# A change to a kernel

A Trainium2 kernel in raw Bass. Each change is traced through the code before it is run; then its result is given, and at the end why.

## The inputs

From the reference program:

~~~python
kernel_name = 'mk_prb_d1_jaxref_r8_05ca56'
~~~

The reference program's inputs, by name, type and shape:

~~~text
L0_attn_x: float32 [16, 256, 128]
L0_attn_conv_w: float32 [128, 1, 4]
L0_attn_conv_b: float32 [128]
L0_attn_W_r: float32 [128, 128]
L0_attn_b_r: float32 [128]
L0_attn_W_i: float32 [128, 128]
L0_attn_b_i: float32 [128]
L0_attn_log_a: float32 [128]
L0_attn_W_out: float32 [128, 128]
L0_attn_gamma: float32 [128]
L0_ffn_Wr: float32 [128, 8]
L0_ffn_W1: float32 [8, 128, 512]
L0_ffn_W2: float32 [8, 512, 128]
~~~

## The kernel

This version passes the check below.

~~~python
from contextlib import ExitStack
import concourse.bass as bass
from concourse import mybir
F32 = mybir.dt.float32
I32 = mybir.dt.int32
F16 = mybir.dt.float16
BF16 = mybir.dt.bfloat16
F32R = mybir.dt.float32r
ALU = mybir.AluOpType
ACT = mybir.ActivationFunctionType
AX_X = mybir.AxisListType.X
P = 128
B, L, D = 16, 256, 128
T = B * L
E, F = 8, 512
CAP = T // E
C = 4
J = T // C // P
NT = C * J
TC = T // C
SC = TC // L
HC = TC // 2
KF = F // P
WW = F + KF * D
NW = 4
ST = CAP // P
NS = E * ST
TAPS = 4
Q = P // C
NB = TC // Q
PARTS = 3
PART_STEP = 2.0 ** 11
LN_EPS = 1e-5
RMS_EPS = 1e-6
LOGA_FLOOR = -20.0
WR_T, WI_T, WO_T = 0, D, 2 * D
ROUTER = 3 * D
CONV_W = ROUTER + E
CONV_B, BIAS_R, BIAS_I, LOG_A = (CONV_W + TAPS + i for i in range(4))
NPAR = LOG_A + 1
def rglru_moe_kernel(nc, x, params, gamma, weights, xn_rows, out):
    x_rows = x.rearrange("b l d -> (b l) d")
    out_rows = out.rearrange("b l d -> (b l) d")
    def chunk_rows(dram, c):
        return dram[c * TC:(c + 1) * TC, :].rearrange("(p j) d -> p (j d)", p=P)
    with ExitStack() as ctx:
        def sb(name, shape, dt=F32):
            return ctx.enter_context(nc.sbuf_tensor(name, shape, dt))
        def psum(name):
            return ctx.enter_context(nc.psum_tensor(name, [P, 512], F32))
        def sem(name):
            return ctx.enter_context(nc.semaphore(name))
        par = sb("par", [P, NPAR])
        gam = sb("gam", [P, D])
        w_raw = sb("w_raw", [P, NW, WW])
        w_hi = sb("w_hi", [P, 2, F], F32R)
        w_lo = sb("w_lo", [P, 2, F], F32R)
        x_tok = sb("x_tok", [P, NT * D])
        xn_tok = sb("xn_tok", [P, NT * D])
        xnT = sb("xnT", [P, T])
        xc = sb("xc", [P, T])
        dec = sb("dec", [P, T])
        inp = sb("inp", [P, T])
        sca = sb("sca", [P, T])
        h_sb = sb("h_sb", [P, KF * CAP])
        xg_hi = sb("xg_hi", [P, CAP], F32R)
        xg_lo = sb("xg_lo", [P, CAP], F32R)
        ident = sb("ident", [P, P])
        same_q = sb("same_q", [P, P], BF16)
        below = sb("below", [P, P], BF16)
        earlier_q = sb("earlier_q", [P, P], BF16)
        ones = sb("ones", [P, P], BF16)
        diag = sb("diag", [P, TAPS, P])
        iota_tok = sb("iota_tok", [P, NB])
        chunk_of = sb("chunk_of", [P, 1])
        tok_id = sb("tok_id", [P, NB], F16)
        ecap = sb("ecap", [P, E])
        emask = sb("emask", [P, NB, E])
        bmask = sb("bmask", [P, E, NB])
        eps = sb("eps", [P, 3])
        quarter = eps[:, 2:3]
        stats = sb("stats", [P, NT, 6])
        mv = sb("mv", [P, NT, 2])
        std = sb("std", [P, NT])
        rstd = sb("rstd", [P, NT])
        nmr = sb("nmr", [P, NT])
        half_b = sb("half_b", [P, 2])
        lna = sb("lna", [P, 8])
        top = sb("top", [P, NB])
        eq = sb("eq", [P, NB, E])
        nth = sb("nth", [P, NB, E])
        shifted = sb("shifted", [P, NB, E])
        onehot = sb("onehot", [P, E, NB], BF16)
        in_row = sb("in_row", [P, E])
        in_row16 = sb("in_row16", [P, E], BF16)
        blocks = sb("blocks", [P, E, NB])
        picked = sb("picked", [P, E, NB])
        first = sb("first", [P, NB])
        rank = sb("rank", [P, NB])
        keep = sb("keep", [P, NB])
        slot = sb("slot", [P, NB])
        over = sb("over", [P, NB])
        dslot = sb("dslot", [P, NB])
        small = sb("small", [P, 8, E])
        slot_i = sb("slot_i", [P, NB], I32)
        hi_i = sb("hi_i", [P, NB], I32)
        lo_i = sb("lo_i", [P, NB], I32)
        lo16 = sb("lo16", [P, NB], F16)
        hi16 = sb("hi16", [P, NB], F16)
        hi_eq = sb("hi_eq", [P, NS, NB], F16)
        hi_val = sb("hi_val", [P, NS, NB], F16)
        prob = sb("prob", [P, NB])
        part = sb("part", [P, PARTS, NB], F16)
        rest = sb("rest", [P, PARTS, NB])
        idx = sb("idx", [P, NS], I32)
        p_slot = sb("p_slot", [P, NS])
        p_sum = sb("p_sum", [P, NS])
        sq = sb("sq", [P, D])
        ssq = sb("ssq", [P, NT])
        rms = sb("rms", [P, NT])
        lgT = dec[:, TC:2 * TC]
        low_eq = sb("low_eq", [P, P, NB], F16)
        hi_part = xn_tok[:, 0:NB * PARTS * NS // 2].bitcast(F16).rearrange("p (k s b) -> p k s b", k=PARTS, s=NS)
        values = inp[:, 2 * TC:4 * TC].bitcast(F16).rearrange("p (v b) -> p v b", b=NB)
        hs = xnT
        gathered = x_tok
        attn = xn_tok
        tp = [psum("tp0"), psum("tp1")]
        gate = [psum("gate0"), psum("gate1")]
        hid = [psum("hid0"), psum("hid1")]
        two = ctx.enter_context(nc.psum_tensor("two", [P, 2 * HC], F32))
        yb, tb = two[:, 0:HC], two[:, HC:2 * HC]
        in_block = yb[:, 0:E * NB]
        before = tb[:, 0:E * NB]
        totals = tb[:, E * NB:E * NB + E]
        table = yb[:, 0:NS]
        p_table = yb[:, NS:NS + PARTS * NS]
        obank = gate
        hbank = [hid[0], hid[1], tp[1]]
        ybank = [tb, yb]
        def tile_of(e, s):
            if e == E - 1 and s < len(hbank):
                return hbank[s][:, 0:D]
            return ybank[e % 2][:, s * D:(s + 1) * D]
        x_in = [sem(f"x_in{c}") for c in range(C)]
        par_in = sem("par_in")
        gam_in = sem("gam_in")
        w_in = [sem(f"w_in{e}") for e in range(E)]
        w_hi_done = sem("w_hi_done")
        w_lo_done = sem("w_lo_done")
        xg_lo_done = sem("xg_lo_done")
        x_out = sem("x_out")
        xn_out = sem("xn_out")
        consts = sem("consts")
        fill = sem("fill")
        stat_done = sem("stat_done")
        aggr_done = sem("aggr_done")
        std_done = sem("std_done")
        rstd_done = sem("rstd_done")
        norm_done = sem("norm_done")
        tp_done = sem("tp_done")
        xnT_done = sem("xnT_done")
        logits_done = sem("logits_done")
        psum_clear = sem("psum_clear")
        valued = sem("valued")
        chunked = sem("chunked")
        nmr_done = sem("nmr_done")
        norm_act = sem("norm_act")
        norm_pool = sem("norm_pool")
        diag_done = sem("diag_done")
        conv_mm = sem("conv_mm")
        route = sem("route")
        onehot_done = sem("onehot_done")
        row_done = sem("row_done")
        in_block_done = sem("in_block_done")
        before_done = sem("before_done")
        shift_done = sem("shift_done")
        exp_done = sem("exp_done")
        hi_done = sem("hi_done")
        low_done = sem("low_done")
        table_done = sem("table_done")
        idx_done = sem("idx_done")
        parts_done = sem("parts_done")
        hi_part_done = sem("hi_part_done")
        p_table_done = sem("p_table_done")
        p_slot_done = sem("p_slot_done")
        coef = sem("coef")
        lna_act = sem("lna_act")
        conv_done = sem("conv_done")
        conv_dve = sem("conv_dve")
        conv_pool = sem("conv_pool")
        tap_done = sem("tap_done")
        gate_mm = sem("gate_mm")
        gate_free = sem("gate_free")
        tanh_r = sem("tanh_r")
        tanh_i = sem("tanh_i")
        decay_done = sem("decay_done")
        square_done = sem("square_done")
        clip_done = sem("clip_done")
        scale_done = sem("scale_done")
        gated_done = sem("gated_done")
        input_done = sem("input_done")
        scan_done = sem("scan_done")
        o_mm = sem("o_mm")
        ssq_done = sem("ssq_done")
        rms_std = sem("rms_std")
        rms_done = sem("rms_done")
        attn_done = sem("attn_done")
        gather_in = [sem(f"gather_in{e}") for e in range(E)]
        xg_tp = sem("xg_tp")
        xg_done = sem("xg_done")
        h_mm = sem("h_mm")
        h_done = sem("h_done")
        y_mm = sem("y_mm")
        y_done = sem("y_done")
        scattered = sem("scattered")
        attn_out = sem("attn_out")
        block = ctx.enter_context(nc.Block())
        DVE_TILES = [(0,)] * (C - 1) + [(0, 1, 4, 5)]
        ACT_TILES = [(1, 4, 5)] * (C - 1) + [(2, 6)]
        POOL_TILES = [(2, 3, 6, 7)] * (C - 1) + [(3, 7)]
        def normalised(eng, c, half):
            for done, tiles in ((norm_done, DVE_TILES), (norm_act, ACT_TILES), (norm_pool, POOL_TILES)):
                eng.wait_ge(done, sum(len(js) for js in tiles[:c]) + sum(j < 4 * (half + 1) for j in tiles[c]))
        @block.sync
        def _(sp):
            for c in range(C):
                sp.dma_start(x_tok[:, c * J * D:(c + 1) * J * D], chunk_rows(x_rows, c)).then_inc(x_in[c], 16)
            for c in range(C):
                normalised(sp, c, 1)
                sp.dma_start(chunk_rows(xn_rows, c), xn_tok[:, c * J * D:(c + 1) * J * D]).then_inc(xn_out, 16)
                sp.wait_ge(x_in[c], 16)
                sp.dma_start(chunk_rows(out_rows, c), x_tok[:, c * J * D:(c + 1) * J * D]).then_inc(x_out, 16)
            for e in range(E):
                if e >= NW:
                    sp.wait_ge(y_mm, e - NW + 1)
                sp.dma_start(w_raw[:, e % NW, :], weights[:, e * WW:(e + 1) * WW]).then_inc(w_in[e], 16)
        EARLY_CONSTS = 3 + 1 + 4
        CONSTS = EARLY_CONSTS + 3
        POOL_CONV, PE_CONV = 2, 2
        GATE_ORDER = (0, 2, 1, 3)
        def gate_count(c):
            return 4 * GATE_ORDER.index(c)
        def convolved(eng, c, half):
            if c < POOL_CONV:
                eng.wait_ge(conv_pool, (TAPS - 1) * (c + 1))
            elif 2 * c < 2 * POOL_CONV + PE_CONV:
                eng.wait_ge(conv_done, 2 * (c - POOL_CONV) + half + 1)
            else:
                eng.wait_ge(conv_dve, TAPS)
        PE_AT = {}
        PE_AFTER = {0: "g3", 3: "p0 p1", 4: "p2 p3", 5: "p4 p5", 6: "p6 p7"}
        ACT_AT = {0: "d0", 1: "d1", 2: "d3", 3: "s1 s2 s3", 4: "q0 q1", 5: "q2 q3", 6: "q4 q5"}
        ACT_AFTER = {0: "g3", 1: "d2", 2: "s0", 6: "q6 q7"}
        DVE_AT = {0: "g0", 1: "k0 g1", 2: "k1 g2", 3: "k3 r0", 4: "r1 o0", 5: "o2 o3", 6: "o4 o5"}
        DVE_LATE = {2: "k2 g3", 4: "o1 r2", 5: "r3"}
        DVE_AFTER = {6: "o6 o7"}
        BEFORE_ATTN = 6
        def stages(plan, e, names):
            for word in plan.get(e, "").split():
                names[word[0]](int(word[1:]))
        @block.gpsimd
        def _(pool):
            g = nc.gpsimd
            g.memset(eps[:, 0:1], LN_EPS).then_inc(consts, 1)
            g.memset(eps[:, 1:2], RMS_EPS).then_inc(consts, 1)
            g.memset(eps[:, 2:3], 0.25).then_inc(consts, 1)
            exact = dict(allow_small_or_imprecise_dtypes=True)
            in_q = [[-Q, C], [0, Q]]
            g.memset(ident[:, :], 0.0).then_inc(fill, 1)
            g.memset(ones[:, :], 1.0).then_inc(fill, 1)
            g.memset(emask[:, :, :], 1.0).then_inc(fill, 1)
            g.memset(bmask[:, :, :], 1.0).then_inc(fill, 1)
            pool.wait_ge(fill, 1)
            g.affine_select(out=ident[:, :], in_=ident[:, :], compare_op=ALU.not_equal, fill=1.0, base=0,
                            pattern=[[-1, P]], channel_multiplier=1).then_inc(consts, 1)
            def normalise(c):
                pool.wait_ge(nmr_done, c + 1)
                for j in POOL_TILES[c]:
                    t = c * J + j
                    g.tensor_scalar(xn_tok[:, t * D:(t + 1) * D], x_tok[:, t * D:(t + 1) * D], rstd[:, t:t + 1],
                                    nmr[:, t:t + 1], ALU.mult, ALU.add).then_inc(norm_pool, 1)
            pool.wait_ge(fill, 4)
            g.memset(emask[:, :, 0:1], 0.0).then_inc(consts, 1)
            g.memset(bmask[:, :, 0:1], 0.0).then_inc(consts, 1)
            g.iota(ecap[:, :], [[CAP, E]], base=0, channel_multiplier=0, **exact).then_inc(consts, 1)
            g.iota(iota_tok[:, :], [[Q, NB]], base=-T // 2, channel_multiplier=1, **exact).then_inc(consts, 1)
            g.iota(values, [[1, P], [0, NB]], base=0, channel_multiplier=0, **exact).then_inc(valued, 1)
            normalise(0)
            g.affine_select(out=same_q[:, :], in_=ones[:, :], compare_op=ALU.is_ge, fill=0.0, base=0,
                            pattern=in_q, channel_multiplier=1).then_inc(fill, 1)
            g.affine_select(out=earlier_q[:, :], in_=ones[:, :], compare_op=ALU.is_gt, fill=0.0, base=0,
                            pattern=[[Q, C], [0, Q]], channel_multiplier=-1).then_inc(consts, 1)
            normalise(1)
            pool.wait_ge(fill, 5)
            g.affine_select(out=same_q[:, :], in_=same_q[:, :], compare_op=ALU.is_ge, fill=0.0, base=Q - 1,
                            pattern=[[Q, C], [0, Q]], channel_multiplier=-1).then_inc(consts, 1)
            pool.wait_ge(consts, CONSTS - 1)
            g.tensor_scalar(below[:, :], same_q[:, :], -1.0, 0.0, ALU.mult, ALU.add).then_inc(fill, 1)
            pool.wait_ge(fill, 6)
            g.affine_select(out=below[:, :], in_=below[:, :], compare_op=ALU.is_ge, fill=0.0, base=0,
                            pattern=[[-1, P]], channel_multiplier=1).then_inc(consts, 1)
            normalise(2)
            added = [0]
            def conv(c):
                dst = xc[:, c * TC:(c + 1) * TC].rearrange("d (s l) -> d s l", l=L)
                for back in range(1, TAPS):
                    src = sca[:, back * TC:(back + 1) * TC].rearrange("d (s l) -> d s l", l=L)
                    pool.wait_ge(tap_done, TAPS * c + back + 1)
                    if back > 1:
                        pool.wait_ge(conv_pool, added[0])
                    added[0] += 1
                    g.tensor_tensor(dst[:, :, back:], dst[:, :, back:], src[:, :, 0:L - back],
                                    ALU.add).then_inc(conv_pool, 1)
            normalise(3)
            for c in range(POOL_CONV):
                conv(c)
            def gather(e):
                for s in range(e * ST, (e + 1) * ST):
                    g.indirect_dma_start(gathered[:, s * D:(s + 1) * D], None, xn_rows,
                                         bass.IndirectOffsetOnAxis(ap=idx[:, s:s + 1], axis=0)
                                         ).then_inc(gather_in[e], 16)
            def scatter(e):
                for s in range(e * ST, (e + 1) * ST):
                    pool.wait_ge(y_done, s + 1 if e == E - 1 else ST * (e + 1))
                    g.indirect_dma_start(out_rows, bass.IndirectOffsetOnAxis(ap=idx[:, s:s + 1], axis=0),
                                         gathered[:, s * D:(s + 1) * D], None,
                                         compute_op=ALU.add).then_inc(scattered, 16)
            pool.wait_ge(xn_out, 16 * C)
            pool.wait_ge(x_out, 16 * C)
            pool.wait_ge(idx_done, 1)
            for e in range(4):
                gather(e)
            for e in range(4, E):
                scatter(e - 4)
                gather(e)
            for e in range(4, BEFORE_ATTN):
                scatter(e)
            pool.wait_ge(scattered, 16 * ST * BEFORE_ATTN)
            for c in range(C):
                pool.wait_ge(attn_done, J * (c + 1))
                g.dma_start(chunk_rows(out_rows, c), attn[:, c * J * D:(c + 1) * J * D],
                            accum_op=ALU.add).then_inc(attn_out, 16)
            pool.wait_ge(attn_out, 16 * C)
            for e in range(BEFORE_ATTN, E):
                scatter(e)
            pool.wait_ge(scattered, 16 * NS)
        @block.tensor
        def _(pe):
            mm = nc.tensor.matmul
            pe.wait_ge(consts, 4)
            def router(n):
                c, half = n // 2, n % 2
                if n == 0:
                    pe.wait_ge(par_in, 16)
                    pe.wait_ge(psum_clear, 1)
                pe.wait_ge(xnT_done, 2 * (c + 1))
                return mm(two[c * Q:c * Q + E, half * HC:(half + 1) * HC], par[:, ROUTER:ROUTER + E],
                          xnT[:, c * TC + half * HC:c * TC + (half + 1) * HC], start=True, stop=True)
            for n in range(2 * C):
                normalised(pe, n // 2, n % 2)
                if n >= 2:
                    pe.wait_ge(xnT_done, n - 1)
                for i in range(4):
                    t = 4 * n + i
                    last = nc.tensor.transpose(tp[n % 2][:, i * P:(i + 1) * P],
                                               xn_tok[:, t * D:(t + 1) * D], ident[:, :])
                last.then_inc(tp_done, 1)
                if n % 2 == 1 and n > 1:
                    router(n - 3)
                    router(n - 2)
            router(2 * C - 2)
            router(2 * C - 1).then_inc(logits_done, 1)
            def conv(i):
                n = 2 * POOL_CONV + i
                if i == 0:
                    pe.wait_ge(diag_done, TAPS)
                elif i >= 2:
                    pe.wait_ge(conv_done, i - 1)
                cols = slice(n * HC, (n + 1) * HC)
                src = xnT[:, cols].rearrange("d (s l) -> d s l", l=L)
                dst = hid[i % 2][:, :].rearrange("d (s l) -> d s l", l=L)
                mm(hid[i % 2][:, :], diag[:, TAPS - 1, :], xnT[:, cols], start=True, stop=False)
                for back in range(1, TAPS):
                    last = mm(dst[:, :, back:], diag[:, TAPS - 1 - back, :], src[:, :, 0:L - back],
                              start=False, stop=(back == TAPS - 1))
                last.then_inc(conv_mm, 1)
            def gate_half(c, i):
                n = gate_count(c) + i
                convolved(pe, c, i % 2)
                if n >= 2:
                    pe.wait_ge(gate_free, n - 1)
                w = WR_T if i < 2 else WI_T
                mm(gate[n % 2][:, :], par[:, w:w + D], xc[:, c * TC + (i % 2) * HC:c * TC + (i % 2 + 1) * HC],
                   start=True, stop=True).then_inc(gate_mm, 1)
            def gates(c):
                for i in range(4):
                    gate_half(c, i)
            conv(0)
            pe.wait_ge(consts, CONSTS)
            pe.wait_ge(onehot_done, 1)
            oh = onehot[:, :, :].rearrange("p e b -> p (e b)")
            mm(in_block, same_q[:, :], oh, start=True, stop=True).then_inc(in_block_done, 1)
            mm(before, below[:, :], oh, start=True, stop=False)
            pe.wait_ge(row_done, 1)
            mm(before, earlier_q[:, :], in_row16[:, :].unsqueeze(2).to_broadcast([P, E, NB]), start=False, stop=True)
            mm(totals, ones[:, :], in_row16[:, :], start=True, stop=True).then_inc(before_done, 1)
            conv(1)
            gates(0)
            pe.wait_ge(hi_done, 1)
            for b in range(NB):
                pe.wait_ge(low_done, b // (NB // 2) + 1)
                last = mm(table, low_eq[:, :, b], hi_val[:, :, b], start=(b == 0), stop=(b == NB - 1))
            last.then_inc(table_done, 1)
            def p_pass():
                pe.wait_ge(hi_part_done, PARTS)
                for b in range(NB):
                    last = mm(p_table, low_eq[:, :, b], hi_part[:, :, :, b],
                              start=(b == 0), stop=(b == NB - 1))
                last.then_inc(p_table_done, 1)
            def turn(e):
                pe.wait_ge(gather_in[e], 16 * ST)
                if e >= 1:
                    pe.wait_ge(xg_lo_done, e)
                for i in range(ST):
                    s = e * ST + i
                    last = nc.tensor.transpose(tp[0][:, i * P:(i + 1) * P],
                                               gathered[:, s * D:(s + 1) * D], ident[:, :])
                last.then_inc(xg_tp, 1)
            def up(e):
                pe.wait_ge(xg_lo_done, e + 1)
                pe.wait_ge(w_lo_done, e + 1)
                if e == 0:
                    pe.wait_ge(conv_done, PE_CONV)
                for k in range(KF):
                    n = e * KF + k
                    if n >= 3:
                        pe.wait_ge(h_done, n - 2)
                    b = hbank[n % 3][:, :]
                    w = slice(k * P, (k + 1) * P)
                    mm(b, w_hi[:, e % 2, w], xg_hi[:, :], start=True, stop=False)
                    mm(b, w_hi[:, e % 2, w], xg_lo[:, :], start=False, stop=False)
                    mm(b, w_lo[:, e % 2, w], xg_hi[:, :], start=False, stop=True).then_inc(h_mm, 1)
            def down(e):
                pe.wait_ge(h_done, KF * (e + 1))
                if e == 0:
                    pe.wait_ge(hi_done, 1)
                elif e == 1:
                    pe.wait_ge(p_slot_done, 1)
                else:
                    pe.wait_ge(y_done, ST * (e - 1))
                for s in range(ST):
                    for k in range(KF):
                        last = mm(tile_of(e, s), h_sb[:, k * CAP + s * P:k * CAP + (s + 1) * P],
                                  w_raw[:, e % NW, F + k * D:F + (k + 1) * D], start=(k == 0), stop=(k == KF - 1))
                    if s == ST - 1 or e == E - 1:
                        last.then_inc(y_mm, 1)
            def project(n):
                c = n // 2
                pe.wait_ge(scan_done, c + 1)
                if n >= 2:
                    pe.wait_ge(attn_done, 4 * (n - 1))
                else:
                    pe.wait_ge(gate_free, 4 * C)
                for i in range(4):
                    j = 4 * (n % 2) + i
                    last = mm(obank[n % 2][:, i * D:(i + 1) * D], hs[:, c * TC + j:(c + 1) * TC:J],
                              par[:, WO_T:WO_T + D], start=True, stop=True)
                last.then_inc(o_mm, 1)
            gates(2)
            gates(1)
            turn(0)
            p_pass()
            up(0)
            names = {"g": gates, "p": project}
            for e in range(E):
                if e + 1 < E:
                    turn(e + 1)
                down(e)
                stages(PE_AT, e, names)
                if e + 1 < E:
                    up(e + 1)
                stages(PE_AFTER, e, names)
        @block.scalar
        def _(act):
            a = nc.scalar.activation
            act.dma_start(par[:, :], params).then_inc(par_in, 16)
            act.dma_start(gam[:, :], gamma.partition_broadcast(P)).then_inc(gam_in, 16)
            def root(c):
                if c == 0:
                    act.wait_ge(consts, 3)
                act.wait_ge(aggr_done, J * (c + 1))
                a(std[:, c * J:(c + 1) * J], mv[:, c * J:(c + 1) * J, 1], ACT.Sqrt,
                  bias=eps[:, 0:1]).then_inc(std_done, 1)
            def normalise(c):
                act.wait_ge(nmr_done, c + 1)
                for j in ACT_TILES[c]:
                    t = c * J + j
                    a(xn_tok[:, t * D:(t + 1) * D], x_tok[:, t * D:(t + 1) * D], ACT.Identity,
                      scale=rstd[:, t:t + 1], bias=nmr[:, t:t + 1]).then_inc(norm_act, 1)
            def untile(n):
                c = n // 2
                act.wait_ge(tp_done, n + 1)
                dst = xnT[:, c * TC:(c + 1) * TC].rearrange("d (p j) -> d j p", j=J)
                a(dst[:, 4 * (n % 2):4 * (n % 2) + 4, :], tp[n % 2][:, :].rearrange("d (j p) -> d j p", j=4),
                  ACT.Copy).then_inc(xnT_done, 1)
            def tap(c, back):
                src = xnT[:, c * TC:(c + 1) * TC]
                k = CONV_W + TAPS - 1 - back
                if c == 0 and back == 0:
                    act.wait_ge(par_in, 16)
                if back == 0:
                    act.wait_ge(xnT_done, 2 * (c + 1))
                    ins = a(xc[:, c * TC:(c + 1) * TC], src, ACT.Identity, scale=par[:, k:k + 1],
                            bias=par[:, CONV_B:CONV_B + 1])
                else:
                    if c >= 1:
                        act.wait_ge(conv_pool, (TAPS - 1) * (c - 1) + back)
                    ins = a(sca[:, back * TC:(back + 1) * TC], src, ACT.Identity, scale=par[:, k:k + 1])
                ins.then_inc(tap_done, 1)
            nc.scalar.preload_act_table_set("natural_log_exp_and_others")
            act.wait_ge(coef, 1)
            a(lna[:, 1:2], lna[:, 0:1], ACT.Exp, scale=-1.0).then_inc(lna_act, 1)
            act.wait_ge(coef, 3)
            a(lna[:, 4:5], lna[:, 3:4], ACT.Ln).then_inc(lna_act, 1)
            nc.scalar.preload_act_table_set("sqrt_and_others")
            root(0)
            normalise(0)
            for c in range(1, C):
                root(c)
                if c == C - 1:
                    tap(0, 0)
                untile(2 * c - 2)
                untile(2 * c - 1)
                normalise(c)
            untile(2 * C - 2)
            untile(2 * C - 1)
            def biased(i):
                act.wait_ge(conv_mm, i + 1)
                n = 2 * POOL_CONV + i
                a(xc[:, n * HC:(n + 1) * HC], hid[i % 2][:, :], ACT.Identity,
                  bias=par[:, CONV_B:CONV_B + 1]).then_inc(conv_done, 1)
            def gates(c):
                if c == 0:
                    act.wait_ge(coef, 7)
                for i, (dst, bias) in enumerate(((dec, 0), (dec, 0), (inp, 1), (inp, 1))):
                    n = gate_count(c) + i
                    act.wait_ge(gate_mm, n + 1)
                    if c == 2 and i == 2:
                        act.wait_ge(low_done, 2)
                    o = c * TC + (i % 2) * HC
                    a(dst[:, o:o + HC], gate[n % 2][:, :], ACT.Tanh, bias=half_b[:, bias:bias + 1],
                      scale=0.5).then_inc(gate_free, 1)
            def decay(c):
                cols = slice(c * TC, (c + 1) * TC)
                act.wait_ge(gate_free, gate_count(c) + 2)
                a(dec[:, cols], dec[:, cols], ACT.Exp, bias=lna[:, 5:6], scale=lna[:, 5:6]).then_inc(decay_done, 1)
                act.wait_ge(decay_done, c + 1)
                act.wait_ge(conv_pool, (TAPS - 1) * POOL_CONV)
                a(sca[:, cols], dec[:, cols], ACT.Square).then_inc(square_done, 1)
            def relu(e):
                for k in range(KF):
                    n = e * KF + k
                    act.wait_ge(h_mm, n + 1)
                    a(h_sb[:, k * CAP:(k + 1) * CAP], hbank[n % 3][:, :], ACT.Relu).then_inc(h_done, 1)
            def lead(e):
                act.wait_ge(w_in[e], 16)
                if e >= 2:
                    act.wait_ge(h_mm, KF * (e - 1))
                a(w_hi[:, e % 2, :], w_raw[:, e % NW, 0:F], ACT.Copy).then_inc(w_hi_done, 1)
            def scale(c):
                cols = slice(c * TC, (c + 1) * TC)
                act.wait_ge(clip_done, c + 1)
                a(sca[:, cols], sca[:, cols], ACT.Sqrt, bias=quarter).then_inc(scale_done, 1)
            def squares(n):
                act.wait_ge(o_mm, n + 1)
                for i in range(4):
                    t = 4 * n + i
                    if t >= 1:
                        act.wait_ge(ssq_done, t)
                    a(sq[:, :], obank[n % 2][:, i * D:(i + 1) * D], ACT.Square,
                      accum_out=ssq[:, t:t + 1]).then_inc(ssq_done, 1)
                act.wait_ge(ssq_done, 4 * (n + 1))
                a(rms[:, 4 * n:4 * n + 4], ssq[:, 4 * n:4 * n + 4], ACT.Sqrt, bias=eps[:, 1:2],
                  scale=1.0 / D).then_inc(rms_std, 1)
            def columns(e):
                act.wait_ge(xg_tp, e + 1)
                a(xg_hi[:, :], tp[0][:, :], ACT.Copy).then_inc(xg_done, 1)
            tap(0, 1)
            tap(0, 2)
            tap(0, 3)
            tap(1, 0)
            tap(1, 1)
            biased(0)
            nc.scalar.preload_act_table_set("exp_and_others")
            act.wait_ge(shift_done, 1)
            a(shifted[:, :, :], shifted[:, :, :], ACT.Exp).then_inc(exp_done, 1)
            tap(1, 2)
            biased(1)
            gates(0)
            tap(1, 3)
            gates(2)
            lead(0)
            gates(1)
            columns(0)
            lead(1)
            relu(0)
            names = {"g": gates, "d": decay, "s": scale, "q": squares}
            for e in range(E):
                if e + 1 < E:
                    columns(e + 1)
                stages(ACT_AT, e, names)
                if e + 1 < E:
                    relu(e + 1)
                if e + 2 < E:
                    lead(e + 2)
                stages(ACT_AFTER, e, names)
        @block.vector
        def _(dve):
            v = nc.vector
            for q in range(C):
                v.memset(chunk_of[q * Q:(q + 1) * Q, :], float((TC - Q) * q)).then_inc(chunked, 1)
            v.memset(two[:, :], 0.0).then_inc(psum_clear, 1)
            log_a = par[:, LOG_A:LOG_A + 1]
            def hold():
                dve.wait_ge(par_in, 16)
                v.tensor_scalar(lna[:, 0:1], log_a, LOGA_FLOOR, None, ALU.max).then_inc(coef, 1)
            def add_one():
                dve.wait_ge(lna_act, 1)
                v.tensor_scalar(lna[:, 2:3], lna[:, 1:2], 1.0, None, ALU.add).then_inc(coef, 1)
            def invert():
                dve.wait_ge(coef, 2)
                v.reciprocal(lna[:, 3:4], lna[:, 2:3]).then_inc(coef, 1)
            coefficient = {3: hold, 5: add_one, 6: invert}
            def moments(c):
                dve.wait_ge(x_in[c], 16)
                for t in range(c * J, (c + 1) * J):
                    v.bn_stats(stats[:, t, :], x_tok[:, t * D:(t + 1) * D]).then_inc(stat_done, 1)
                    if t in coefficient:
                        coefficient[t]()
                for t in range(c * J, (c + 1) * J):
                    dve.wait_ge(stat_done, t + 1)
                    v.bn_aggr(mv[:, t, :], stats[:, t, :]).then_inc(aggr_done, 1)
            def normalise(c):
                dve.wait_ge(std_done, c + 1)
                v.reciprocal(rstd[:, c * J:(c + 1) * J], std[:, c * J:(c + 1) * J]).then_inc(rstd_done, 1)
                dve.wait_ge(rstd_done, c + 1)
                cols = slice(c * J, (c + 1) * J)
                v.scalar_tensor_tensor(nmr[:, cols], mv[:, cols, 0], -1.0, rstd[:, cols], ALU.mult,
                                       ALU.mult).then_inc(nmr_done, 1)
                for j in DVE_TILES[c]:
                    t = c * J + j
                    v.tensor_scalar(xn_tok[:, t * D:(t + 1) * D], x_tok[:, t * D:(t + 1) * D], mv[:, t, 0:1],
                                    rstd[:, t:t + 1], ALU.subtract, ALU.mult).then_inc(norm_done, 1)
            moments(0)
            moments(1)
            normalise(0)
            moments(2)
            normalise(1)
            moments(3)
            normalise(2)
            normalise(3)
            dve.wait_ge(consts, 4)
            for k in range(TAPS):
                v.tensor_scalar(diag[:, k, :], ident[:, :], par[:, CONV_W + k:CONV_W + k + 1], None,
                                ALU.mult).then_inc(diag_done, 1)
            v.tensor_scalar(lna[:, 6:7], log_a, -LOGA_FLOOR, 0.0, ALU.add, ALU.min).then_inc(coef, 1)
            v.tensor_scalar(half_b[:, :], par[:, BIAS_R:BIAS_I + 1], 0.5, None, ALU.mult).then_inc(coef, 1)
            dve.wait_ge(coef, 5)
            dve.wait_ge(lna_act, 2)
            v.tensor_scalar(lna[:, 5:6], lna[:, 4:5], lna[:, 6:7], 4.0, ALU.add, ALU.mult).then_inc(coef, 1)
            dve.wait_ge(consts, EARLY_CONSTS)
            dve.wait_ge(chunked, C)
            v.tensor_scalar(tok_id[:, :], iota_tok[:, :], chunk_of[:, 0:1], None, ALU.add).then_inc(coef, 1)
            dve.wait_ge(coef, 7)
            results = [0]
            def put(ins):
                results[0] += 1
                ins.then_inc(route, 1)
                return results[0]
            def need(n):
                dve.wait_ge(route, n)
            def per_token(ap):
                return ap.unsqueeze(2).to_broadcast([P, NB, E])
            def per_token_eb(ap):
                return ap.unsqueeze(1).to_broadcast([P, E, NB])
            def per_expert(ap):
                return ap.unsqueeze(2).to_broadcast([P, E, NB])
            def over_experts(ap):
                return ap.rearrange("p e b -> p b e")
            dve.wait_ge(logits_done, 1)
            need(put(v.transpose(lgT, two[:, :])))
            lg = lgT.rearrange("p (b w) -> p b w", w=Q)[:, :, 0:E]
            need(put(v.tensor_reduce(top[:, :], lg, AX_X, ALU.max)))
            equal = put(v.tensor_tensor(eq[:, :, :], lg, per_token(top[:, :]), ALU.is_equal))
            v.tensor_tensor(shifted[:, :, :], lg, per_token(top[:, :]), ALU.subtract).then_inc(shift_done, 1)
            need(equal)
            need(put(v.tensor_tensor_scan(nth[:, :, :].rearrange("p b e -> p (b e)"),
                                          emask[:, :, :].rearrange("p b e -> p (b e)"),
                                          eq[:, :, :].rearrange("p b e -> p (b e)"), 0.0, ALU.mult, ALU.add)))
            v.scalar_tensor_tensor(over_experts(onehot[:, :, :]), nth[:, :, :], 1.0, eq[:, :, :], ALU.is_equal,
                                   ALU.mult).then_inc(onehot_done, 1)
            dve.wait_ge(onehot_done, 1)
            need(put(v.tensor_reduce(in_row[:, :], onehot[:, :, :], AX_X, ALU.add)))
            v.tensor_copy(in_row16[:, :], in_row[:, :]).then_inc(row_done, 1)
            product = put(v.tensor_tensor(picked[:, :, :], onehot[:, :, :], per_expert(ecap[:, :]), ALU.mult))
            dve.wait_ge(in_block_done, 1)
            counted = put(v.tensor_tensor_scan(blocks[:, :, :].rearrange("p e b -> p (e b)"),
                                               bmask[:, :, :].rearrange("p e b -> p (e b)"),
                                               in_block, 0.0, ALU.mult, ALU.add))
            need(product)
            based = put(v.tensor_reduce(first[:, :], over_experts(picked[:, :, :]), AX_X, ALU.add))
            kept, free, drop, free_before, drop_before, one = (small[:, i, :] for i in range(6))
            unit = put(v.memset(small[:, 5:6, :], 1.0))
            dve.wait_ge(before_done, 1)
            kept_n = put(v.tensor_scalar(kept, totals, float(CAP), None, ALU.min))
            need(counted)
            wide = put(v.tensor_tensor(blocks[:, :, :].rearrange("p e b -> p (e b)"),
                                       blocks[:, :, :].rearrange("p e b -> p (e b)"), before, ALU.add))
            need(kept_n)
            free_n = put(v.tensor_scalar(free, kept, -1.0, float(CAP), ALU.mult, ALU.add))
            drop_n = put(v.tensor_tensor(drop, totals, kept, ALU.subtract))
            need(wide)
            product = put(v.tensor_tensor(picked[:, :, :], blocks[:, :, :], onehot[:, :, :], ALU.mult))
            need(max(free_n, drop_n, unit))
            fsum = put(v.tensor_tensor_scan(free_before, one, free, 0.0, ALU.mult, ALU.add))
            dsum = put(v.tensor_tensor_scan(drop_before, one, drop, 0.0, ALU.mult, ALU.add))
            need(product)
            ranked = put(v.tensor_reduce(rank[:, :], over_experts(picked[:, :, :]), AX_X, ALU.add))
            need(fsum)
            fbefore = put(v.tensor_tensor(free_before, free_before, free, ALU.subtract))
            need(dsum)
            need(put(v.tensor_tensor(drop_before, drop_before, drop, ALU.subtract)))
            need(ranked)
            product = put(v.tensor_tensor(picked[:, :, :], per_expert(drop_before), onehot[:, :, :], ALU.mult))
            kept_tok = put(v.tensor_scalar(keep[:, :], rank[:, :], float(CAP), None, ALU.is_lt))
            need(based)
            slotted = put(v.tensor_tensor(slot[:, :], rank[:, :], first[:, :], ALU.add))
            need(product)
            need(put(v.tensor_reduce(over[:, :], over_experts(picked[:, :, :]), AX_X, ALU.add)))
            need(put(v.scalar_tensor_tensor(over[:, :], rank[:, :], -float(CAP), over[:, :], ALU.add, ALU.add)))
            need(fbefore)
            need(put(v.tensor_tensor(picked[:, :, :], per_token_eb(over[:, :]), per_expert(free_before), ALU.is_ge)))
            need(put(v.tensor_tensor(picked[:, :, :], picked[:, :, :], per_expert(kept), ALU.mult)))
            need(put(v.tensor_reduce(dslot[:, :], over_experts(picked[:, :, :]), AX_X, ALU.add)))
            need(put(v.tensor_tensor(dslot[:, :], dslot[:, :], over[:, :], ALU.add)))
            need(slotted)
            need(put(v.tensor_tensor(slot[:, :], slot[:, :], dslot[:, :], ALU.subtract)))
            need(kept_tok)
            need(put(v.tensor_tensor(slot[:, :], slot[:, :], keep[:, :], ALU.mult)))
            need(put(v.tensor_tensor(slot_i[:, :], slot[:, :], dslot[:, :], ALU.add)))
            low = put(v.tensor_scalar(lo_i[:, :], slot_i[:, :], P - 1, None, ALU.bitwise_and))
            high = put(v.tensor_scalar(hi_i[:, :], slot_i[:, :], 7, None, ALU.logical_shift_right))
            need(low)
            low = put(v.tensor_copy(lo16[:, :], lo_i[:, :]))
            need(high)
            high = put(v.tensor_copy(hi16[:, :], hi_i[:, :]))
            def per_value(ap, n):
                return ap.unsqueeze(1).to_broadcast([P, n, ap.shape[-1]])
            dve.wait_ge(valued, 1)
            need(high)
            need(put(v.tensor_tensor(hi_eq[:, :, :], values[:, 0:NS, :], per_value(hi16[:, :], NS), ALU.is_equal)))
            v.tensor_tensor(hi_val[:, :, :], hi_eq[:, :, :], per_value(tok_id[:, :], NS), ALU.mult).then_inc(hi_done, 1)
            need(low)
            for half in range(2):
                b = slice(half * NB // 2, (half + 1) * NB // 2)
                v.tensor_tensor(low_eq[:, :, b], values[:, :, b], per_value(lo16[:, b], P),
                                ALU.is_equal).then_inc(low_done, 1)
            dve.wait_ge(table_done, 1)
            v.tensor_scalar(idx[:, :], table, float(T // 2), None, ALU.add).then_inc(idx_done, 1)
            dve.wait_ge(exp_done, 1)
            need(put(v.tensor_reduce(top[:, :], shifted[:, :, :], AX_X, ALU.add)))
            need(put(v.reciprocal(prob[:, :], top[:, :])))
            need(put(v.tensor_tensor(rest[:, 0, :], prob[:, :], keep[:, :], ALU.mult)))
            for k in range(PARTS):
                need(put(v.tensor_copy(part[:, k, :], rest[:, k, :])))
                if k + 1 < PARTS:
                    need(put(v.tensor_tensor(rest[:, k + 1, :], rest[:, k, :], part[:, k, :], ALU.subtract)))
                    need(put(v.tensor_scalar(rest[:, k + 1, :], rest[:, k + 1, :], PART_STEP, None, ALU.mult)))
            def tap(back):
                cols = slice((C - 1) * TC, T)
                src = xnT[:, cols].rearrange("d (s l) -> d s l", l=L)
                dst = xc[:, cols].rearrange("d (s l) -> d s l", l=L)
                k = CONV_W + TAPS - 1 - back
                if back == 0:
                    v.tensor_scalar(xc[:, cols], xnT[:, cols], par[:, k:k + 1], par[:, CONV_B:CONV_B + 1],
                                    ALU.mult, ALU.add).then_inc(conv_dve, 1)
                else:
                    dve.wait_ge(conv_dve, back)
                    v.scalar_tensor_tensor(dst[:, :, back:], src[:, :, 0:L - back], par[:, k:k + 1], dst[:, :, back:],
                                           ALU.mult, ALU.add).then_inc(conv_dve, 1)
            def high_parts():
                dve.wait_ge(xn_out, 16 * C)
                for k in range(PARTS):
                    v.tensor_tensor(hi_part[:, k, :, :], hi_eq[:, :, :], per_value(part[:, k, :], NS),
                                    ALU.mult).then_inc(hi_part_done, 1)
            def slot_probabilities():
                dve.wait_ge(p_table_done, 1)
                pt = p_table.rearrange("p (k s) -> p k s", s=NS)
                need(put(v.tensor_copy(p_sum[:, :], pt[:, PARTS - 1, :])))
                for k in range(PARTS - 2, -1, -1):
                    ins = v.scalar_tensor_tensor(p_sum[:, :] if k else p_slot[:, :], p_sum[:, :], 1.0 / PART_STEP,
                                                 pt[:, k, :], ALU.mult, ALU.add)
                    if k:
                        need(put(ins))
                    else:
                        ins.then_inc(p_slot_done, 1)
                dve.wait_ge(p_slot_done, 1)
            def weights_rest(e):
                dve.wait_ge(w_hi_done, e + 1)
                v.tensor_tensor(w_lo[:, e % 2, :], w_raw[:, e % NW, 0:F], w_hi[:, e % 2, :].bitcast(F32),
                                ALU.subtract).then_inc(w_lo_done, 1)
            def columns_rest(e):
                dve.wait_ge(xg_done, e + 1)
                v.tensor_tensor(xg_lo[:, :], tp[0][:, :], xg_hi[:, :].bitcast(F32), ALU.subtract).then_inc(xg_lo_done, 1)
            def clip(c):
                cols = slice(c * TC, (c + 1) * TC)
                dve.wait_ge(square_done, c + 1)
                v.tensor_scalar(sca[:, cols], sca[:, cols], 1.0, -0.25, ALU.min, ALU.mult).then_inc(clip_done, 1)
            def gated(c):
                cols = slice(c * TC, (c + 1) * TC)
                dve.wait_ge(gate_free, gate_count(c) + 4)
                if 2 * c < 2 * POOL_CONV + PE_CONV:
                    convolved(dve, c, 1)
                v.scalar_tensor_tensor(inp[:, cols], inp[:, cols], 1.0, xc[:, cols], ALU.add,
                                       ALU.mult).then_inc(gated_done, 1)
            def recur(c):
                cols = slice(c * TC, (c + 1) * TC)
                dve.wait_ge(scale_done, c + 1)
                dve.wait_ge(gated_done, c + 1)
                v.tensor_tensor(inp[:, cols], inp[:, cols], sca[:, cols], ALU.mult).then_inc(input_done, 1)
                dve.wait_ge(input_done, c + 1)
                for s in range(SC):
                    o = c * TC + s * L
                    last = v.tensor_tensor_scan(hs[:, o:o + L], dec[:, o:o + L], inp[:, o:o + L], 0.0,
                                                ALU.mult, ALU.add)
                last.then_inc(scan_done, 1)
            def weigh(e):
                if e < E - 1:
                    dve.wait_ge(y_mm, e + 1)
                    s = slice(e * ST * D, (e + 1) * ST * D)
                    v.tensor_tensor(gathered[:, s].rearrange("p (s d) -> p s d", d=D),
                                    ybank[e % 2][:, :].rearrange("p (s d) -> p s d", d=D),
                                    p_slot[:, e * ST:(e + 1) * ST].unsqueeze(2).to_broadcast([P, ST, D]),
                                    ALU.mult).then_inc(y_done, ST)
                    return
                for s in range(ST):
                    dve.wait_ge(y_mm, e + 1 + s)
                    t = e * ST + s
                    v.tensor_scalar(gathered[:, t * D:(t + 1) * D], tile_of(e, s), p_slot[:, t:t + 1], None,
                                    ALU.mult).then_inc(y_done, 1)
            def rows(n):
                dve.wait_ge(rms_std, n + 1)
                if n == 0:
                    dve.wait_ge(gam_in, 16)
                    dve.wait_ge(xn_out, 16 * C)
                v.reciprocal(rms[:, 4 * n:4 * n + 4], rms[:, 4 * n:4 * n + 4]).then_inc(rms_done, 1)
                dve.wait_ge(rms_done, n + 1)
                for i in range(4):
                    t = 4 * n + i
                    v.scalar_tensor_tensor(attn[:, t * D:(t + 1) * D], obank[n % 2][:, i * D:(i + 1) * D],
                                           rms[:, t:t + 1], gam[:, :], ALU.mult, ALU.mult).then_inc(attn_done, 1)
            high_parts()
            weights_rest(0)
            tap(0)
            tap(1)
            columns_rest(0)
            weights_rest(1)
            slot_probabilities()
            tap(2)
            tap(3)
            names = {"g": gated, "k": clip, "r": recur, "o": rows}
            for e in range(E):
                if e + 1 < E:
                    columns_rest(e + 1)
                stages(DVE_AT, e, names)
                weigh(e)
                stages(DVE_LATE, e, names)
                if e + 2 < E:
                    weights_rest(e + 2)
                stages(DVE_AFTER, e, names)
def kernel(**inputs):
    import numpy as _np
    import concourse.bacc as _bacc
    from concourse.bass_utils import run_bass_kernel_spmd as _run
    a = {k[3:]: _np.ascontiguousarray(v) for k, v in inputs.items()}
    params = _np.concatenate([
        a["attn_W_r"].T, a["attn_W_i"].T, a["attn_W_out"].T, a["ffn_Wr"],
        a["attn_conv_w"].reshape(D, TAPS), a["attn_conv_b"].reshape(D, 1), a["attn_b_r"].reshape(D, 1),
        a["attn_b_i"].reshape(D, 1), a["attn_log_a"].reshape(D, 1)], axis=1)
    arrays = {
        "in_x": a["attn_x"],
        "in_params": _np.ascontiguousarray(params),
        "in_gamma": a["attn_gamma"],
        "in_weights": _np.ascontiguousarray(_np.concatenate([
            a["ffn_W1"].transpose(1, 0, 2),
            a["ffn_W2"].reshape(E, KF, P, D).transpose(2, 0, 1, 3).reshape(P, E, KF * D)], axis=2).reshape(P, E * WW)),
    }
    nc = _bacc.Bacc("TRN2", target_bir_lowering=False, num_devices=1)
    args = [nc.dram_tensor(n, v.shape, mybir.dt.from_np(v.dtype), kind="ExternalInput").ap()
            for n, v in arrays.items()]
    xn_rows = nc.dram_tensor("xn_rows", (T, D), F32, kind="Internal").ap()
    out = nc.dram_tensor("out_0", (B, L, D), F32, kind="ExternalOutput").ap()
    rglru_moe_kernel(nc, *args, xn_rows, out)
    r = _run(nc, [arrays], core_ids=[0])
    return r.results[0]["out_0"]
~~~

## The check

Each version is built for the chip and then run in the instruction-level simulator with its race detector on. The run must end, and the outputs must be finite and agree with the reference within bounds. A version can fail by a data race, a semaphore race, a deadlock, NaN or inf, wrong values, a read of memory that it has not written, or a refusal by the build. The simulator fills memory that was never written with NaN and refuses most reads of bytes that still belong to an earlier tile. The race detector takes semaphore waits and drains, with what follows from them, as order. Queue order serves between TensorE's matmuls and transposes, except in the row-tile case below; on another engine it does not order a compute instruction's write after an earlier compute instruction's read, whatever the distance. It also counts as data races, when nothing orders them, two engines on one PSUM bank and 32-partition quadrant, reads included; two matmuls from different row tiles of one tiling mode into one bank and quadrant; and two Pool instructions in which different Q7 cores both read or both write the same 16 partitions, the cores being counted from each operand's start partition. A wait on an engine's compute instruction covers its earlier compute instructions. Most reads of SBUF or PSUM bytes last written under another tensor's name are refused, padding included.

## Change 1, to the kernel above

~~~diff
--- before.py
+++ after.py
@@ -139,10 +139,11 @@
         hbank = [hid[0], hid[1], tp[1]]
         ybank = [tb, yb]
         def tile_of(e, s):
-            if e == E - 1 and s < len(hbank):
-                return hbank[s][:, 0:D]
+            if e == E - 1 and s >= 1:
+                return hbank[s - 1][:, 0:D]
             return ybank[e % 2][:, s * D:(s + 1) * D]
         x_in = [sem(f"x_in{c}") for c in range(C)]
+        x_first = sem("x_first")
         par_in = sem("par_in")
         gam_in = sem("gam_in")
         w_in = [sem(f"w_in{e}") for e in range(E)]
@@ -224,11 +225,16 @@
                 eng.wait_ge(done, sum(len(js) for js in tiles[:c]) + sum(j < 4 * (half + 1) for j in tiles[c]))
         @block.sync
         def _(sp):
-            for c in range(C):
+            half = J * D // 2
+            sp.dma_start(x_tok[:, 0:half], chunk_rows(x_rows, 0)[:, 0:half]).then_inc(x_first, 16)
+            sp.dma_start(x_tok[:, half:2 * half], chunk_rows(x_rows, 0)[:, half:]).then_inc(x_in[0], 16)
+            for c in range(1, C):
                 sp.dma_start(x_tok[:, c * J * D:(c + 1) * J * D], chunk_rows(x_rows, c)).then_inc(x_in[c], 16)
             for c in range(C):
                 normalised(sp, c, 1)
                 sp.dma_start(chunk_rows(xn_rows, c), xn_tok[:, c * J * D:(c + 1) * J * D]).then_inc(xn_out, 16)
+                if c == 0:
+                    sp.wait_ge(x_first, 16)
                 sp.wait_ge(x_in[c], 16)
                 sp.dma_start(chunk_rows(out_rows, c), x_tok[:, c * J * D:(c + 1) * J * D]).then_inc(x_out, 16)
             for e in range(E):
@@ -442,7 +448,6 @@
                     mm(b, w_hi[:, e % 2, w], xg_lo[:, :], start=False, stop=False)
                     mm(b, w_lo[:, e % 2, w], xg_hi[:, :], start=False, stop=True).then_inc(h_mm, 1)
             def down(e):
-                pe.wait_ge(h_done, KF * (e + 1))
                 if e == 0:
                     pe.wait_ge(hi_done, 1)
                 elif e == 1:
@@ -451,6 +456,8 @@
                     pe.wait_ge(y_done, ST * (e - 1))
                 for s in range(ST):
                     for k in range(KF):
+                        if s == 0:
+                            pe.wait_ge(h_done, KF * e + k + 1)
                         last = mm(tile_of(e, s), h_sb[:, k * CAP + s * P:k * CAP + (s + 1) * P],
                                   w_raw[:, e % NW, F + k * D:F + (k + 1) * D], start=(k == 0), stop=(k == KF - 1))
                     if s == ST - 1 or e == E - 1:
@@ -525,16 +532,19 @@
             a(lna[:, 4:5], lna[:, 3:4], ACT.Ln).then_inc(lna_act, 1)
             nc.scalar.preload_act_table_set("sqrt_and_others")
             root(0)
+            root(1)
             normalise(0)
-            for c in range(1, C):
-                root(c)
-                if c == C - 1:
-                    tap(0, 0)
+            for c in range(1, C - 1):
                 untile(2 * c - 2)
                 untile(2 * c - 1)
+                root(c + 1)
                 normalise(c)
+            normalise(C - 1)
+            untile(2 * C - 4)
+            untile(2 * C - 3)
             untile(2 * C - 2)
             untile(2 * C - 1)
+            tap(0, 0)
             def biased(i):
                 act.wait_ge(conv_mm, i + 1)
                 n = 2 * POOL_CONV + i
@@ -633,8 +643,11 @@
                 v.reciprocal(lna[:, 3:4], lna[:, 2:3]).then_inc(coef, 1)
             coefficient = {3: hold, 5: add_one, 6: invert}
             def moments(c):
-                dve.wait_ge(x_in[c], 16)
                 for t in range(c * J, (c + 1) * J):
+                    if t == 0:
+                        dve.wait_ge(x_first, 16)
+                    elif t == J // 2 or t % J == 0:
+                        dve.wait_ge(x_in[c], 16)
                     v.bn_stats(stats[:, t, :], x_tok[:, t * D:(t + 1) * D]).then_inc(stat_done, 1)
                     if t in coefficient:
                         coefficient[t]()
~~~

### Trace

1. The diff, in order.
 - `tile_of`: for e=7, s=0 moves to `ybank[1]`=`yb`; s=1,2,3 move to `hid[0]`, `hid[1]`, `tp[1]`.
 - `x_first`: a new semaphore.
 - sync: chunk 0 of x is loaded as two DMAs, into `x_tok[:, 0:512]` (`x_first`) and `x_tok[:, 512:1024]` (`x_in[0]`); the copy to `out` gains a wait.
 - `down`: the wait on `h_done` moves from the top into the s=0 loop, one per k.
 - ACT: `root`, `untile`, `normalise` and `tap(0, 0)` are reordered.
 - DVE `moments`: the input wait moves into the loop.

2. The sizes. T=4096, TC=1024, J=8, HC=512, CAP=512, ST=4, KF=4. `half = J * D // 2` is 512, four tiles of 128 columns. `chunk_rows(x_rows, 0)` is [128, 1024] with a contiguous last dim, so both slices are [128, 512] on each side. They are plain fp32 copies over 128 partitions and cover tiles 0–3 and 4–7 without overlap.

3. Could a reader of chunk 0 see only half of it? In `moments(0)`, t=0 waits `x_first` ≥ 16, which covers t=0..3. At t=4, `t == J // 2` waits `x_in[0]` ≥ 16, covering 4..7. For c=1, t=8 gives `t % J == 0` and waits `x_in[1]`; t=16 and t=24 do likewise. t=4 occurs only for c=0. Each semaphore belongs to one DMA, so 16 means all data landed, as the Trainium skill's DMA page states for the full increment. ACT and Pool read `x_tok` after `nmr_done` ≥ 1, which DVE issues after both waits. SP waits on both before it copies to `out`. Every reader is covered.

4. Do the coefficient steps inside `moments` still move? `hold` at t=3 waits `par_in`; `add_one` at t=5 waits `lna_act` ≥ 1, which ACT raises before `root(0)`; `invert` at t=6 waits `coef` ≥ 2. ACT's second operation waits `coef` ≥ 3, given at t=6. None depends on the ACT work that moved.

5. Does the new ACT order meet DVE's in a cycle? DVE runs m0, m1, n0, m2, n1, m3, n2, n3. ACT `root(0)` needs `aggr_done` 8 and `root(1)` needs 16; m0 and m1 need nothing from the roots. n0 needs `std_done` 1, then ACT `normalise(0)` gets `nmr_done` 1. `untile(0)` and `untile(1)` need `tp_done` 1 and 2, for which PE needs chunk 0 from DVE, ACT and Pool; ACT's share is already issued. `root(2)` needs `aggr_done` 24; m2 follows n0, so it arrives. n1 needs `std_done` 2, already given. ACT `normalise(1)`, then `untile(2)`, `untile(3)`; PE n=2 and n=3 wait `xnT_done` 1 and 2, given. `root(3)` needs 32, and m3 follows n1. n2 and n3 need `std_done` 3 and 4, both issued before ACT `normalise(2)` and `normalise(3)`. No cycle up to here.

6. The tail: ACT then runs `untile(4)` to `untile(7)`. PE at n=4 waits `xnT_done` 3 and at n=5 waits 4, both done; after n=5 come `router(2)` and `router(3)` on `xnT_done` 4. n=6 waits 5 and n=7 waits 6, supplied by `untile(4)` and `untile(5)`, which need `tp_done` 5 and 6. `router(4)` and `router(5)` need 6, `router(6)` and `router(7)` need 8. Pool's `normalise` depends on `nmr_done`, and its `conv(0)` comes only after `normalise(3)`. It terminates.

7. Does moving `tap(0, 0)` leave an access unordered? It waits `par_in` and `xnT_done` ≥ 2 and writes `xc[:, 0:1024]`, which nothing wrote earlier. The next ACT tap is still `tap(0, 1)`, so `tap_done` counts 1, 2, 3, 4 as before, and Pool's first add waits 2, covering `tap(0, 0)` as an earlier instruction. `tap(0, 1)` reads `xnT` without its own wait, but the wait inside `tap(0, 0)` precedes it on ACT. `tap(1, 0)` waits 4. `std` and `mv` columns per chunk are disjoint, so `root(1)` before `normalise(0)` touches nothing shared.

8. Do counted waits still name the same tiles? `norm_act` grows by 3, 3, 3, 2 in chunk order 0..3, as `normalised` sums. `std_done` grows in chunk order, and `xnT_done` in n order. No wait can be met by a different increment.

9. `down`: could a matmul read `h_sb` before ReLU writes it? For s=0, k, the wait is `h_done` ≥ 4e+k+1, and block k comes from n=4e+k, the increment of just that number. For e=0: 1, 2, 3, 4; for e=3: 13..16; for e=7: 29..32. At s=1..3 all four have been waited on. Concurrently ACT writes block k+1 while PE reads block k: disjoint columns. ACT's later overwrite in `relu(e+1)` waits `h_mm` from `up(e+1)`, issued on PE after `down(e)`; matmuls complete in program order, as the Trainium skill's TensorE page states. That closes the write after read.

10. What else did the top wait cover? PSUM of `ybank[e % 2]`: e=0 writes `tb` after `hi_done`, beyond DVE's reads of `before` and `totals`; e=1 writes `yb` after `p_slot_done`; e≥2 waits `y_done` ≥ 4(e−1), so `weigh(e-2)` has finished. Those waits stay ahead of the first matmul. ACT reading `hbank` meanwhile is in other banks. Weights: `up(e)` waited `w_lo_done` e+1, which follows ACT's wait on `w_in[e]`.

11. e=7 in detail. s=0 writes `yb[:, 0:128]` after `y_done` ≥ 24, so `weigh(5)`, the last reader of `yb`, is done; `weigh(6)` may still read `tb`, another 2 KiB bank. By the end of s=0, `h_done` is 32. The last ReLU readers are n=30 on `hid[0]`, n=31 on `hid[1]`, n=29 on `tp[1]`, all at or below 32, so s=1..3 write free banks. Does the suspicious alternative exist, a hidden-bank write before 32? No: only s=0 runs before, and it is in `yb`.

12. `weigh(7)` waits `y_mm` ≥ 8, 9, 10, 11. Experts 0..6 give 7, then each s gives one, so the wait matches its tile. While DVE reads `yb`, PE writes `hid[0]`, and so on: always different banks. `tile_of` is shared by both sides, so they agree. The SP weight loads stop at `y_mm` 4 for e=7 and are unaffected.

13. Forecast: no place fails. The riskiest new access is the e=7, s=0 write into `yb` while ReLU still drains the hidden banks. It is closed by `pe.wait_ge(y_done, ST * (e - 1))` for the bank and `pe.wait_ge(h_done, KF * e + k + 1)` for the operand. The ACT reordering is the next risk, and the traced counts complete. A pass is expected.

Verdict before the run: it passes the check (chance of passing: 95 in 100).

### Result

The version passed the check.

## Why change 1 passed

A near version failed with a data race:

~~~text
PsumBankConflict: PSUM bank conflict (core 0): PE WRITE(hid0) and the earlier Activation READ(hid0) both use PSUM bank 4, partitions 0-31, and nothing orders them: the earlier instruction is Activation instruction #143 and engine PE is only synchronized with Activation instructions through #141.
Prior Instruction I-1338 : ACT Activation wait:S[h_mm]>=31 out=[dt.float32@h_sb_set+1024:[[2048, 128], [1, 512]]] in=[dt.float32@hid0_set:[[512, 128], [1, 512]], 0, 1, 0] func=ActivationFunctionType.Relu  update:S[h_done]++1
[cut]
~~~

From that version to this one:

~~~diff
--- before.py
+++ after.py
@@ -140,6 +140,6 @@
         ybank = [tb, yb]
         def tile_of(e, s):
-            if e == E - 1 and s < len(hbank):
-                return hbank[s][:, 0:D]
+            if e == E - 1 and s >= 1:
+                return hbank[s - 1][:, 0:D]
             return ybank[e % 2][:, s * D:(s + 1) * D]
         x_in = [sem(f"x_in{c}") for c in range(C)]
~~~

The weakest place is the last expert's first down tile. `down(7)` starts s=0, k=0 with `h_done` ≥ 29, from `pe.wait_ge(h_done, KF * e + k + 1)`, so ReLUs n=29, 30 and 31 may still be reading `tp[1]`, `hid[0]` and `hid[1]`. `return ybank[e % 2][:, s * D:(s + 1) * D]` puts s=0 in `yb`, which `y_done` ≥ 24 has freed from `weigh(5)`. The k=3 trip raises the wait to 32, so s=1 to 3 enter the hidden banks only after every ReLU.

The near version differs only in `tile_of`: its s=0 goes to `hid[0]`. The message names the reader: `wait:S[h_mm]>=31` and output `h_sb_set+1024` are n=30, k=2 of expert 7, which reads `hid0`. PE is ordered only through #141; #143 is n=30, so #141 is likely n=28, the ReLU behind `h_done` ≥ 29. The kernel before the change also sent s=0 to `hid[0]`, but there `pe.wait_ge(h_done, KF * (e + 1))` required 32 first.

The deciding rule, in the check's text and the message, is that two engines on one PSUM bank and quadrant need an order. The Trainium skill's PSUM page says such an overlap raises `PSUM_COLLISION` on the chip. This version was not run there.

The trace in hindsight. Step 11 decided it: s=0 of expert 7 writes `yb` after `y_done` ≥ 24, and by the end of s=0 `h_done` is 32, which covers n=29, 30 and 31 (they need 30, 31 and 32). Its question about a hidden-bank write before 32 is the very fault of the near version. Step 9 gave the waits 29 to 32 and closed the `h_sb` reads; step 12 matched `y_mm` 8 to 11 to the tiles. The pass agrees with steps 3 and 5 to 8 on the split load and the ACT order in the simulator. No step rested on left-out lines.

To carry over. When one wait is split into per-block waits, check what else the old wait ordered, here the ReLU reads of the PSUM banks that the first output tile reuses, not only the operand it names.
